# A change to a kernel

A Trainium2 kernel in raw Bass. Each change is traced through the code before it is run; then its result is given, and at the end why.

## The kernel

This version passes the check below. Parts that the changes do not touch are left out, as marked.

~~~python
from contextlib import ExitStack
import concourse.bass as bass
from concourse import mybir
P = 128
D = 64
ALU = mybir.AluOpType
ACT = mybir.ActivationFunctionType
F32 = mybir.dt.float32
F16 = mybir.dt.float16
BF16 = mybir.dt.bfloat16
I32 = mybir.dt.int32
AX_X = mybir.AxisListType.X
EPS = 1e-5
SLOPE = 0.2
# ... lines 15 to 17 left out
INV_SQRT2 = 0.7071067811865476
X_BOUND = float(D) ** 0.5
def gnn_stack(nc, x, adj, w_gat0, w_gat0_t, a_gat0, w0, b0, wa, ba, wh_t, bh, wo_t, bo, gamma, beta,
              w_gat3, w_gat3_t, a_gat3, out):
    B, N, _ = x.shape
    T = N // P
    H = bh.shape[0]
    HALF = N // 2
    TD = T * D
# ... lines 27 to 32 stand in the diff
        def ps(name, shape, dt=F32):
            return ctx.enter_context(nc.psum_tensor(name, shape, dt))
        def sem(name):
            return ctx.enter_context(nc.semaphore(name))
        X = sb("X", [P, B * TD])
        mask_t = sb("mask_t", [P, T, N], BF16)
# ... lines 39 to 45 stand in the diff
        wh = sb("wh", [P, H, D])
        wo = sb("wo", [P, 2, D])
# ... lines 48 to 51 left out
        wa_bc = sb("wa_bc", [P, D])
        ba_bc = sb("ba_bc", [P, D])
        w0_c = sb("w0_c", [P, 1])
        b0_c = sb("b0_c", [P, 1])
        rng_z = sb("rng_z", [P, 2])
        rng_abs = sb("rng_abs", [P, 2])
        rng_log = sb("rng_log", [P, 2])
        pair_lift = sb("pair_lift", [P, 1])
        shift_bc = sb("shift_bc", [P, D])
        ln_sum = sb("ln_sum", [P, T])
        ln_mean = sb("ln_mean", [P, T])
# ... lines 63 to 68 stand in the diff
        h_t = sb("h_t", [P, 2, HALF])
        V = sb("V", [P, 3, T, D + 2])
        ring = sb("ring", [P, NW, N])
        accs = sb("accs", [P, T, D + 1])
        recip = sb("recip", [P, T])
        o = sb("o", [P, TD])
# ... lines 75 to 80 left out
        below = sb("below", [P, TD])
        z_t = sb("z_t", [P, 2, N])
# ... lines 83 to 89 left out
        EV_both = sb("EV_both", [P, 4 * TD])
        EV = EV_both[:, 0:2 * TD].rearrange("p (t n) -> p t n", t=T)
        EV_rest = EV_both[:, 2 * TD:4 * TD].rearrange("p (t n) -> p t n", t=T)
        parts = sb("parts", [P, 2, 3, T, 2 * D], BF16)
        FA = sb("FA", [P, 2, 2, N], F16)
        hi = sb("hi", [P, 2, HALF], F16)
        lo = sb("lo", [P, 2, HALF], F16)
        sq = sb("sq", [P, TD])
# ... lines 98 to 101 left out
        z = EV_both[:, :].rearrange("p (t n) -> p t n", t=T)
        z2, on_xc, leaky, on_y = relu_z, sp_log, score, zt
        on_sum = sb("on_sum", [P, T])
        on_mean = sb("on_mean", [P, T])
# ... lines 106 to 112 stand in the diff
        AX_both = ps("AX", [P, 2, HALF])
        AX = [AX_both[:, k, :] for k in range(2)]
        def tiles(ap):
            return ap.rearrange("p (t d) -> p t d", t=T)
        def x_of(b):
            return tiles(X[:, bass.ds(b * TD, TD)])
        def cols(ap):
            return ap.unsqueeze(2).broadcast_to([P, T, D])
        def chans(ap):
            return ap.unsqueeze(1).broadcast_to([P, T, D])
        def acc_of(t):
            return ACC[:, t // 4, (t % 4) * (D + 1):(t % 4 + 1) * (D + 1)]
        acc_all = ACC[:, :, 0:4 * (D + 1)].rearrange("p a (t n) -> p a t n", t=4)
# ... lines 126 to 132 stand in the diff
            (w_gat_t[:, 0, :], w_gat0_t), (w_gat_t[:, 1, :], w_gat3_t),
            (a_gat[:, 0, :], a_gat0), (a_gat[:, 1, :], a_gat3),
            (wh[0:D, :, :], wh_t), (wh[D:P, :, :], wh_t), (wo[:, :, :], wo_t.rearrange("(c k) d -> k c d", c=2)),
            (bh_bc[:, :, :], bh.partition_broadcast(P)), (bo_bc[:, :], bo.partition_broadcast(P)),
            (gamma_bc[:, :], gamma.partition_broadcast(P)), (beta_bc[:, :], beta.partition_broadcast(P)),
            (wa_bc[:, :], wa.partition_broadcast(P)), (ba_bc[:, :], ba.partition_broadcast(P)),
# ... lines 139 to 145 stand in the diff
        ident_zeroed = sem("ident_zeroed")
        consts_dve = sem("consts_dve")
        ident_made = sem("ident_made")
        consts_made = sem("consts_made")
        mask_row_made = sem("mask_row_made")
        mask_turned = sem("mask_turned")
        mask_copied = sem("mask_copied")
        self_copied = sem("self_copied")
        self_made = sem("self_made")
        wg_full = sem("wg_full")
# ... lines 156 to 161 stand in the diff
        ax_full = [sem("ax_full0"), sem("ax_full1")]
        ax_free = [sem("ax_free0"), sem("ax_free1")]
# ... lines 164 to 183 left out
        x_done = [sem(f"x_done{layer}") for layer in range(4)]
# ... lines 185 to 210 left out
        on_pool = sem("on_pool")
        def wait(eng, s, value):
            if not isinstance(value, int) or value > 0:
                eng.wait_ge(s, value)
        def exists(b):
            return 0 <= b < B
        TILE0 = {0: 0, 2: B * T, 3: B * T * (2 + H)}
# ... lines 218 to 223 stand in the diff
        for b in range(B):
            kinds = [("head", 0), ("head", 1)] + ([("out", None)] if b else []) + [("head", 2), ("head", 3)]
# ... lines 226 to 229 left out
        def is_head(u, h):
            return u is not None and u["kind"] == "head" and u["h"] == h
# ... lines 232 to 237 left out
        AX_AT = {}
# ... lines 239 to 280 left out
        for u in UNITS[:-1]:
# ... lines 282 to 285 left out
            if is_head(u, 0) and u["b"] > 0:
                place_pair("Z", u["b"] - 1, 2)
            if is_head(u, 2) and u["b"] + 1 < B:
                place_norm(2, u["b"] + 1)
            if is_head(u, 3):
                place_pair("Z", u["b"], 0)
        place_pair("Z", B - 1, 2)
        place_values(LAST)
# ... lines 294 to 299 stand in the diff
                if k == B - 2:
# ... lines 301 to 305 left out
        @block.sync
# ... lines 307 to 317 stand in the diff
                sp.wait_ge(hi_made, u["n"] + 1)
                for half in range(2):
                    cols_of = slice(half * HALF, (half + 1) * HALF)
                    own = slice(half * D, (half + 1) * D)
                    sp.dma_start(FA[0:D, par, 0, cols_of], hi[own, par, :]).then_inc(moved, 16)
                    sp.dma_start(FA[D:P, par, 1, cols_of], hi[own, par, :]).then_inc(moved, 16)
                sp.wait_ge(lo_made, u["n"] + 1)
                for half in range(2):
                    cols_of = slice(half * HALF, (half + 1) * HALF)
                    own = slice(half * D, (half + 1) * D)
                    sp.dma_start(FA[D:P, par, 0, cols_of], lo[own, par, :]).then_inc(moved, 16)
                    sp.dma_start(FA[0:D, par, 1, cols_of], lo[own, par, :]).then_inc(moved, 16)
            ov = out.rearrange("b (t p) d -> p b t d", p=P)
            for b in range(B):
                sp.wait_ge(x_done[3], b + 1)
                sp.dma_start(ov[:, b], Xv[:, b]).then_inc(out_written, 16)
            sp.wait_ge(out_written, 16 * B)
        @block.gpsimd
        def _(pool):
# ... lines 337 to 341 left out
            pool.tensor_copy(ident_bf[:, :], ident[:, :]).then_inc(ident_made, 1)
# ... lines 343 to 362 stand in the diff
                pool.tensor_tensor(y, by_half(tiles(ln_xc[:, :])), by_half(cols(ln_rstd[:, :])), ALU.mult)\
                    .then_inc(ln_pool, 1)
            def y_is_read(job):
                k, n = job
                pool.wait_ge(ax_full[k], n + 1)
            def add_diagonal(jt):
                blk = slice(jt * P, (jt + 1) * P)
                pool.wait_ge(mask_copied, T)
                pool.tensor_copy(mask_self_t[:, jt, :], mask_t[:, jt, :]).then_inc(self_copied, 1)
# ... lines 372 to 375 left out
            def gat_divide(layer, b):
                n = G0[layer] + b
                pool.wait_ge(gat_recip, n + 1)
                wait(pool, x_done[layer], b)
                pool.tensor_tensor(tiles(o[:, :]), accs[:, :, 1:D + 1], cols(recip[:, :]), ALU.mult).then_inc(gat_o, 1)
            def gat_add(layer, b):
                if layer == 0:
                    pool.wait_ge(elu_made, b + 1)
# ... lines 384 to 395 stand in the diff
                pool.wait_ge(gat_v_copied, n + 1)
# ... lines 397 to 417 stand in the diff
                        add_diagonal(cur - 2)
# ... lines 419 to 424 left out
            def channel_step(k, par):
                b = k + 4
                if exists(b):
                    wait(pool, ch_zt, b)
                    if b == 0:
                        y_is_read(AX_AT["T", 0, B - 1])
                    ln_scale(1, b)
                b = k + 2
                if exists(b):
                    pool.wait_ge(ch_feat, b + 1)
                    wait(pool, ch_e, b)
# ... lines 436 to 452 left out
            def out_center(n):
                pool.wait_ge(on_dve, 4 * n + 2)
                pool.tensor_tensor(tiles(on_xc[:, :]), tiles(z2[:, :]), cols(on_mean[:, :]), ALU.subtract)\
                    .then_inc(on_pool, 1)
                pool.wait_ge(on_pool, 6 * n + 1)
                pool.tensor_tensor(ln_sq[:, :], on_xc[:, :], on_xc[:, :], ALU.mult).then_inc(on_pool, 1)
            def values(u):
                own = V[:, u["n"] % 3, :, 1:D + 1]
                bias = bo_bc[:, :] if u["kind"] == "out" else bh_bc[:, u["h"], :]
                pool.wait_ge(v_copied, u["n"] + 1)
                pool.tensor_tensor(own, own, chans(bias), ALU.add).then_inc(v_made, 1)
            def divide(u):
                dst = tiles(z2[:, :]) if u["kind"] == "out" else z[:, :, u["h"] * D:(u["h"] + 1) * D]
                pool.wait_ge(z_epi, 3 * u["n"] + 2)
                pool.tensor_tensor(dst, tiles(leaky[:, :]), cols(recip[:, :]), ALU.mult).then_inc(z_epi, 1)
            def dot_unit(u):
# ... lines 469 to 473 left out
                if is_head(u, 3) and b > 0:
                    out_scale(b - 1)
                if is_head(u, 0) and b + 1 < B:
                    ln_center(2, b + 1)
# ... lines 478 to 485 stand in the diff
                divide(UNITS[LAST["n"] - 1])
                values(LAST)
                divide(LAST)
                out_center(B - 1)
# ... lines 490 to 496 stand in the diff
                pool.wait_ge(on_pool, 6 * n + 4)
                pool.tensor_tensor(tiles(on_y[:, :]), tiles(on_y[:, :]), chans(gamma_bc[:, :]), ALU.mult)\
                    .then_inc(on_pool, 1)
                pool.wait_ge(on_pool, 6 * n + 5)
                pool.tensor_tensor(tiles(on_y[:, :]), tiles(on_y[:, :]), chans(beta_bc[:, :]), ALU.add)\
                    .then_inc(on_pool, 1)
# ... lines 503 to 507 left out
        def _(act):
# ... lines 509 to 524 stand in the diff
                act.activation(h_t[:, b % 2, :], AX[k][:, :], ACT.Relu).then_inc(h_ready, 1)
                act.wait_ge(h_ready, H0[layer] + b + 1)
                act.sem_inc(ax_free[k], 1)
            def copy_acc(through=ACT.Copy):
                act.activation(accs_4d, acc_all, through).then_inc(acc_copied, 1)
            def gat_sums(layer, b):
# ... lines 531 to 533 left out
                wait(act, gat_o, G0[layer] + b)
                copy_acc(ACT.Relu if layer == 3 else ACT.Copy)
            def gat_below(b):
                act.wait_ge(gat_o, b + 1)
                act.activation(below[:, :], o[:, :], ACT.Relu, scale=-1.0).then_inc(elu_below, 1)
                act.wait_ge(elu_below, b + 1)
                act.activation(below[:, :], below[:, :], ACT.Exp, scale=-1.0).then_inc(elu_exp, 1)
            def gat_factors(layer, b):
                n, par, buf = G0[layer] + b, b % 2, gat_buf(b)
                for half in range(2):
                    k, at = AX_AT["GV", layer, b, half]
                    act.wait_ge(ax_full[k], at + 1)
                act.activation(halves_of(V[:, buf, :, 1:D + 1]), V_FULL, ACT.Copy).then_inc(gat_v_copied, 1)
# ... lines 547 to 550 left out
                act.activation(V[:, buf, :, 0], f2[:, par, :], ACT.Exp, bias=node_bias[:, par:par + 1], scale=SLOPE)\
                    .then_inc(node_made, 1)
                act.activation(pair_q[:, par, :], f2[:, par, :], ACT.Exp, bias=pair_bias[:, par:par + 1],
                               scale=1.0 - SLOPE).then_inc(pair_made, 1)
                act.wait_ge(f1_full, n + 1)
                act.activation(S[par][:, :], S[par][:, :], ACT.Relu, bias=f2_peak[:, par:par + 1])\
                    .then_inc(gain_clamped, 1)
# ... lines 558 to 568 stand in the diff
                    if cur + 1 < B:
# ... lines 570 to 580 left out
            def channel_step(k, par):
                b = k + 1
                if exists(b):
                    act.wait_ge(ch_ev, b + 1)
                    wait(act, ch_full, b - 1)
                    act.activation(parts[:, 1 - par, 0], EV[:, :, :], ACT.Copy).then_inc(ch_p1, 1)
                b = k + 3
                if exists(b):
                    act.wait_ge(ch_zt, b + 1)
                    act.activation(az[:, :], zt[:, :], ACT.Abs, bias=b0_c[:, :]).then_inc(ch_az, 1)
                    act.wait_ge(ch_az, b + 1)
                    act.activation(sp_log[:, :], az[:, :], ACT.Exp, scale=-1.0).then_inc(ch_exp, 1)
                    act.wait_ge(ch_exp, b + 1)
                    act.activation(sp_log[:, :], sp_log[:, :], ACT.Ln, bias=1.0).then_inc(ch_log, 1)
                b = k + 1
                if exists(b):
                    act.wait_ge(ch_r1, b + 1)
                    act.activation(parts[:, 1 - par, 1], EV_rest[:, :, :], ACT.Copy).then_inc(ch_p2, 1)
                b = k + 2
                if exists(b):
                    act.wait_ge(ch_score, b + 1)
                    wait(act, ch_r1, b)
                    act.activation(EV[:, :, D:2 * D], tiles(score[:, :]), ACT.Exp).then_inc(ch_e, 1)
# ... lines 604 to 618 left out
            def values(u):
# ... lines 620 to 624 left out
                act.activation(halves_of(V[:, u["n"] % 3, :, 1:D + 1]), V_FULL, ACT.Copy).then_inc(v_copied, 1)
# ... lines 626 to 629 left out
            def features(u):
# ... lines 631 to 634 left out
                act.activation(hi[:, buf_of(u), :], AX[k][:, :], ACT.Copy).then_inc(hi_made, 1)
# ... lines 636 to 677 left out
        @block.vector
# ... lines 679 to 720 stand in the diff
                dve.tensor_scalar(ln_ve[:, :], ln_var[:, :], 1.0 / D, EPS, ALU.mult, ALU.add).then_inc(ln_dve, 1)
            def gat_weights(layer, b, jt):
                m, par = TILE0[layer] + T * b + jt, b % 2
                if jt == 0:
                    dve.wait_ge(pair_made, G0[layer] + b + 1)
                    dve.wait_ge(gain_made, G0[layer] + b + 1)
                wait(dve, pv_done, m - NW + 1)
                dve.scalar_tensor_tensor(out=ring[:, jt, :], in0=S[par][:, :], scalar=pair_q[:, par, jt:jt + 1],
                                         in1=mask_t[:, jt, :], op0=ALU.max, op1=ALU.mult).then_inc(weight_done, 1)
            def node_max(layer, b):
                n, par = G0[layer] + b, b % 2
                for half in range(2):
                    k, at = AX_AT["GF", layer, b, half]
                    dve.wait_ge(ax_full[k], at + 1)
                wait(dve, pair_made, n - 1)
# ... lines 736 to 740 left out
                dve.tensor_reduce(f2_max[:, :], f2[:, par, :], AX_X, ALU.max).then_inc(f2_maxed, 1)
            def node_peak(layer, b):
# ... lines 743 to 745 left out
                dve.tensor_reduce(f2_peak[:, par:par + 1], AX[k][:, 0:P], AX_X, ALU.max).then_inc(f2_biased, 1)
                dve.wait_ge(f2_biased, 3 * n + 1)
                dve.sem_inc(ax_free[k], 1)
                dve.tensor_scalar(node_bias[:, par:par + 1], f2_peak[:, par:par + 1], -SLOPE, NODE_LIFT,
                                  ALU.mult, ALU.add).then_inc(f2_biased, 1)
                dve.tensor_scalar(pair_bias[:, par:par + 1], f2_peak[:, par:par + 1], SLOPE - 1.0, PAIR_LIFT,
                                  ALU.mult, ALU.add).then_inc(f2_biased, 1)
            def gat_reciprocal(layer, b):
                n = G0[layer] + b
                dve.wait_ge(acc_copied, UNIT0[layer] + b + 1)
                dve.reciprocal(recip[:, :], accs[:, :, 0]).then_inc(gat_recip, 1)
            def gat_elu(b):
                dve.wait_ge(elu_exp, b + 1)
# ... lines 759 to 783 stand in the diff
                            gat_elu(cur - 1)
# ... lines 785 to 790 left out
                    gat_elu(B - 1)
            def channel_step(k, par):
                b = k + 3
                if exists(b):
                    dve.wait_ge(ln_pool, 4 * (B + b) + 4)
                    wait(dve, ch_az, b)
                    dve.tensor_scalar(zt[:, :], ln_y[:, :], 0.0, w0_c[:, :], ALU.max, ALU.mult).then_inc(ch_zt, 1)
                    dve.wait_ge(ch_zt, b + 1)
                    dve.tensor_scalar(relu_z[:, :], zt[:, :], b0_c[:, :], 0.0, ALU.add, ALU.max).then_inc(ch_relu, 1)
                b = k + 4
                if exists(b):
                    ln_var_of(1, b)
                b = k + 1
                if exists(b):
                    dve.wait_ge(ch_p1, b + 1)
                    dve.tensor_tensor(EV_rest[:, :, :], EV[:, :, :], parts[:, 1 - par, 0], ALU.subtract)\
                        .then_inc(ch_r1, 1)
                b = k + 5
                if exists(b):
                    ln_mean_of(1, b)
                b = k + 3
                if exists(b):
                    dve.wait_ge(ch_log, b + 1)
                    dve.wait_ge(ch_relu, b + 1)
                    wait(dve, ch_ev, b - 1)
                    dve.tensor_tensor(feat[:, 1 - par, :], relu_z[:, :], sp_log[:, :], ALU.add).then_inc(ch_feat, 1)
# ... lines 817 to 822 left out
                if exists(b):
                    wait(dve, x_done[0], B)
                    sums = S[1 - par][:, :].rearrange("p (t n) -> p t n", t=T)
                    dve.wait_ge(ch_full, b + 1)
                    dve.reciprocal(tiles(ch_rden[:, :]), sums[:, :, D:2 * D]).then_inc(ch_recip, 1)
                    dve.wait_ge(ch_recip, b + 1)
                    dve.tensor_tensor(tiles(o[:, :]), sums[:, :, 0:D], tiles(ch_rden[:, :]), ALU.mult).then_inc(ch_o, 1)
                    dve.wait_ge(ch_o, b + 1)
                    dve.tensor_tensor(x_of(b), x_of(b), tiles(o[:, :]), ALU.add).then_inc(x_done[1], 1)
# ... lines 832 to 839 left out
            def epilogue(u):
                dve.wait_ge(acc_copied, UNIT0[2] + u["n"] + 1)
                dve.reciprocal(recip[:, :], accs[:, :, D]).then_inc(z_epi, 1)
                dve.scalar_tensor_tensor(out=tiles(leaky[:, :]), in0=accs[:, :, 0:D], scalar=SLOPE,
                                         in1=accs[:, :, 0:D], op0=ALU.mult, op1=ALU.max).then_inc(z_epi, 1)
            def feature_rest(u):
# ... lines 846 to 848 left out
                dve.tensor_tensor(lo[:, par, :], AX[k][:, :], hi[:, par, :], ALU.subtract).then_inc(lo_made, 1)
                dve.wait_ge(lo_made, u["n"] + 1)
                dve.sem_inc(ax_free[k], 1)
            def norms(u):
                n = 3 * u["n"]
                dve.wait_ge(sq_made, u["n"] + 1)
                dve.tensor_reduce(norm2[:, :], tiles(sq[:, :]), AX_X, ALU.add).then_inc(bound_dve, 1)
                dve.wait_ge(bound_dve, n + 1)
                dve.tensor_reduce(norm2_max[:, :], norm2[:, :], AX_X, ALU.max).then_inc(bound_dve, 1)
            def bias(u):
# ... lines 859 to 861 left out
                dve.tensor_reduce(norm2_all[:, :], AX[k][:, 0:P], AX_X, ALU.max).then_inc(ax_free[k], 1)
# ... lines 863 to 865 left out
            def out_mean(n):
                dve.wait_ge(z_epi, 3 * next(u["n"] for u in UNITS if u["kind"] == "out" and u["b"] == n) + 3)
                dve.tensor_reduce(on_sum[:, :], tiles(z2[:, :]), AX_X, ALU.add).then_inc(on_dve, 1)
                dve.wait_ge(on_dve, 4 * n + 1)
                dve.tensor_scalar(on_mean[:, :], on_sum[:, :], 1.0 / D, None, ALU.mult).then_inc(on_dve, 1)
            def out_var(n):
                dve.wait_ge(on_pool, 6 * n + 2)
                dve.tensor_reduce(on_var[:, :], tiles(ln_sq[:, :]), AX_X, ALU.add).then_inc(on_dve, 1)
                dve.wait_ge(on_dve, 4 * n + 3)
                dve.tensor_scalar(on_ve[:, :], on_var[:, :], 1.0 / D, EPS, ALU.mult, ALU.add).then_inc(on_dve, 1)
            def out_add(n):
                dve.wait_ge(on_pool, 6 * n + 6)
                dve.tensor_tensor(x_of(n), x_of(n), tiles(on_y[:, :]), ALU.add).then_inc(x_done[2], 1)
            def dot_unit(u, jt):
                b, nxt = u["b"], after(u)
                if jt == 0 and is_head(u, 3) and b > 0:
# ... lines 882 to 888 left out
                if jt == 4 and nxt:
                    bias(nxt)
                if jt == 6 and is_head(u, 0) and b + 1 < B:
# ... lines 892 to 899 stand in the diff
                norms(u)
                feature_rest(u)
            def dot_layer():
                bias(UNITS[0])
                for u in UNITS:
# ... lines 905 to 907 left out
                    if u["n"] + 2 == len(UNITS):
                        epilogue(u)
                        features(LAST)
                        bias(LAST)
# ... lines 912 to 922 left out
        def _(pe):
            pe.wait_ge(const_in, 16 * len(consts))
            for layer in range(2):
                for c in range(2):
                    last = pe.matmul(AX[0][c * CUT:(c + 1) * CUT, 2 * layer:2 * layer + 2], w_gat_t[:, layer, :],
# ... lines 928 to 949 stand in the diff
                last.then_inc(ax_full[k], 1)
            def node_tiles(b, t, half, c):
                return h_t[half * D:(half + 1) * D, b % 2, t * P + c * CUT:t * P + (c + 1) * CUT]
            def spread(k, column):
                for c in range(2):
                    last = pe.matmul(AX[k][c * CUT:(c + 1) * CUT, 0:P], column.broadcast_to([P, CUT]), ident[:, :],
                                     start=True, stop=True, skip_group_check=True)
                last.then_inc(ax_full[k], 1)
            def weigh(n, jt, values):
                pe.wait_ge(weight_done, n + 1)
                for t in range(T):
                    for c in range(2):
                        rows = slice(c * CUT, (c + 1) * CUT)
                        last = pe.matmul(acc_of(t)[rows, :], ring[:, jt, t * P + c * CUT:t * P + (c + 1) * CUT],
# ... lines 964 to 966 left out
            def gat_sums(layer, b, jt):
                n, buf = G0[layer] + b, gat_buf(b)
                if jt == 0:
                    pe.wait_ge(v_scaled, n + 1)
                    wait(pe, acc_copied, UNIT0[layer] + b)
# ... lines 972 to 985 left out
            def gat_nodes(layer, b):
# ... lines 987 to 999 left out
                elif layer == 3:
                    pe.wait_ge(exp_done, T * len(UNITS))
                for half in range(2):
                    own = slice(half * D, (half + 1) * D)
                    for c in range(2):
                        last = pe.matmul(S[par][c * CUT:(c + 1) * CUT, half * HALF:(half + 1) * HALF],
                                         w_gat[own, w, D:D + 1].broadcast_to([D, CUT]), h_t[own, par, :],
                                         start=True, stop=True, skip_group_check=True)
                last.then_inc(f1_full, 1)
            def spread_peak(layer, b):
# ... lines 1010 to 1023 stand in the diff
                        if jt == 0 and cur + 1 < B:
# ... lines 1025 to 1031 left out
            def channel_step(k, par):
# ... lines 1033 to 1037 left out
                wait(pe, x_done[1], k - 1)
# ... lines 1039 to 1045 left out
            def dots(m):
# ... lines 1047 to 1050 left out
                if m < 2:
                    pe.wait_ge(x_done[1], B - 1 + jt)
# ... lines 1053 to 1101 left out
            def features(u):
# ... lines 1103 to 1105 left out
                for i in chunks:
                    for half in range(2):
                        own = slice(half * D, (half + 1) * D)
# ... lines 1109 to 1181 left out
~~~

## The check

Each version is built for the chip and then run in the instruction-level simulator with its race detector on. The run must end, and the outputs must be finite and agree with the reference within bounds. A version can fail by a data race, a semaphore race, a deadlock, NaN or inf, wrong values, a read of memory that it has not written, or a refusal by the build. The simulator fills memory that was never written with NaN and refuses most reads of bytes that still belong to an earlier tile.

## Change 1, to the kernel above

~~~diff
--- before.py
+++ after.py
@@ -27,6 +27,7 @@
     NW = 8
     CUT = P // 2
     LAG = 3
+    EARLY = 4
     with ExitStack() as ctx:
         def sb(name, shape, dt=F32):
             return ctx.enter_context(nc.sbuf_tensor(name, shape, dt))
@@ -39,7 +40,7 @@
         mask_self_t = sb("mask_self_t", [P, T, N], BF16)
         ident = sb("ident", [P, P])
         ident_bf = sb("ident_bf", [P, P], BF16)
-        neg_half = sb("neg_half", [P, T])
+        neg_half = sb("neg_half", [P, EARLY * T])
         w_gat = sb("w_gat", [P, 2, D + 2])
         w_gat_t = sb("w_gat_t", [D, 2, D])
         a_gat = sb("a_gat", [D, 2, 2])
@@ -63,6 +64,10 @@
         ln_var = sb("ln_var", [P, T])
         ln_ve = sb("ln_ve", [P, T])
         ln_rstd = sb("ln_rstd", [P, T])
+        st_mean = sb("st_mean", [P, 2, B * T])
+        st_ve = sb("st_ve", [P, 2, B * T])
+        st_rstd = sb("st_rstd", [P, 2, B * T])
+        st_x = sb("st_x", [P, 2, TD])
         ln_xc = sb("ln_xc", [P, TD])
         ln_sq = sb("ln_sq", [P, TD])
         ln_y = sb("ln_y", [P, TD])
@@ -106,7 +111,7 @@
         on_var = sb("on_var", [P, T])
         on_ve = sb("on_ve", [P, T])
         on_rstd = sb("on_rstd", [P, T])
-        adj_rows = EV_both[:, 0:2 * N].bitcast(I32).rearrange("p (k n) -> p k n", k=2)
+        adj_rows = ring[:, :, :].bitcast(I32)
         mask_row = FA[:, 0, :, :].bitcast(BF16)
         S = [ps("S0", [P, N]), ps("S1", [P, N])]
         ACC = ps("ACC", [P, 2, HALF])
@@ -126,7 +131,7 @@
         V_FULL = AX_both[:, :, 0:T // 2 * D].rearrange("p h (t d) -> p h t d", t=T // 2)
         def halves_of(ap):
             return ap.rearrange("p (h t) d -> p h t d", h=2)
-        MT = [S[k][:, 0:N // 2].bitcast(BF16) for k in range(2)]
+        MT = [ACC[:, k, :].bitcast(BF16) for k in range(2)]
         consts = [
             (w_gat[0:D, 0, 0:D], w_gat0), (w_gat[D:P, 0, 0:D], w_gat0),
             (w_gat[0:D, 1, 0:D], w_gat3), (w_gat[D:P, 1, 0:D], w_gat3),
@@ -139,7 +144,7 @@
             (w0_c[:, :], w0.partition_broadcast(P)), (b0_c[:, :], b0.partition_broadcast(P)),
         ]
         accs_4d = accs[:, :, :].rearrange("p (a t) n -> p a t n", a=2)
-        x_in = sem("x_in")
+        x_in = [sem(f"x_in{b}") for b in range(B)]
         const_in = sem("const_in")
         adj_in = [sem(f"adj_in{t}") for t in range(T)]
         out_written = sem("out_written")
@@ -156,6 +161,11 @@
         wg_copied = sem("wg_copied")
         range_dve = sem("range_dve")
         range_act = sem("range_act")
+        st_mean_made = sem("st_mean_made")
+        st_squared = sem("st_squared")
+        st_var_made = sem("st_var_made")
+        st_rstd_made = sem("st_rstd_made")
+        y_made = sem("y_made")
         ln_dve = sem("ln_dve")
         ln_pool = sem("ln_pool")
         h_ready = sem("h_ready")
@@ -218,6 +228,10 @@
         UNIT0 = {0: 0, 2: B, 3: B * (2 + H)}
         H0 = {0: 0, 2: B, 3: 2 * B}
         G0 = {0: 0, 3: B}
+        def stat_of(ap, layer, b, count=1):
+            return ap[:, layer // 3, b * T:(b + count) * T]
+        def rstd_at(layer, b):
+            return max(b - EARLY + 2, 1) if layer == 0 else B - EARLY + 2 + b
         def gat_buf(b):
             return 2 * (b % 2)
         UNITS = []
@@ -294,6 +308,10 @@
         place_features(LAST)
         place_bound(LAST)
         place_gat(3)
+        def late_stats(layer, cur):
+            if layer == 0:
+                return cur + EARLY if cur + EARLY < B else None
+            return {1: B - 2, 3: B - 1}.get(cur)
         STEPS_BESIDE = {1: -5, 2: -4, 4: -3, 5: -2, 7: -1}
         def channel_layer(step, first_norm, first_unit):
             for k in range(B + 1):
@@ -307,11 +325,12 @@
         def _(sp):
             xv = x.rearrange("b (t p) d -> p b t d", p=P)
             Xv = X[:, :].rearrange("p (b t d) -> p b t d", b=B, t=T)
-            for b in range(B):
-                sp.dma_start(Xv[:, b], xv[:, b]).then_inc(x_in, 16)
+            for b in range(EARLY):
+                sp.dma_start(Xv[:, b], xv[:, b]).then_inc(x_in[b], 16)
             for t in range(T):
-                wait(sp, mask_row_made, t - 1)
-                sp.dma_start(adj_rows[:, t % 2, :], adj[t * P:(t + 1) * P, :]).then_inc(adj_in[t], 16)
+                sp.dma_start(adj_rows[:, t, :], adj[t * P:(t + 1) * P, :]).then_inc(adj_in[t], 16)
+            for b in range(EARLY, B):
+                sp.dma_start(Xv[:, b], xv[:, b]).then_inc(x_in[b], 16)
             for u in UNITS:
                 par = buf_of(u)
                 moved = features_in[par]
@@ -343,20 +362,51 @@
             pool.memset(neg_half[:, :], -0.5).then_inc(consts_made, 1)
             for k in range(3):
                 pool.memset(V[:, k, :, D + 1:D + 2], 1.0).then_inc(consts_made, 1)
-            pool.wait_ge(const_in, 16 * len(consts))
             pool.wait_ge(consts_made, 4)
-            pool.wait_ge(x_in, 16 * B)
+            def stat_center(layer, b):
+                n = G0[layer] + b
+                sx = st_x[:, n % 2, :]
+                wait(pool, st_var_made, 2 * n - 2)
+                pool.wait_ge(st_mean_made, 2 * n + 2)
+                pool.tensor_tensor(tiles(sx), x_of(b), cols(stat_of(st_mean, layer, b)), ALU.subtract)\
+                    .then_inc(st_squared, 1)
+                pool.wait_ge(st_squared, 2 * n + 1)
+                pool.tensor_tensor(sx, sx, sx, ALU.mult).then_inc(st_squared, 1)
+            def stat_rstd(layer, b, count=1):
+                pool.wait_ge(st_var_made, 2 * (G0[layer] + b + count))
+                pool.tensor_tensor(stat_of(st_rstd, layer, b, count), stat_of(st_ve, layer, b, count),
+                                   neg_half[:, 0:count * T], ALU.pow).then_inc(st_rstd_made, 1)
+            def gat_norm(layer, b):
+                n = G0[layer] + b
+                if layer == 0:
+                    pool.wait_ge(x_in[b], 16)
+                pool.wait_ge(st_rstd_made, rstd_at(layer, b))
+                wait(pool, y_made, 2 * n)
+                if layer == 3 and b == 0:
+                    pool.wait_ge(ln_pool, 4 * 2 * B)
+                pool.tensor_tensor(tiles(ln_xc[:, :]), x_of(b), cols(stat_of(st_mean, layer, b)), ALU.subtract)\
+                    .then_inc(y_made, 1)
+                if b > 0:
+                    y_is_read(AX_AT["T", layer, b - 1])
+                elif layer == 3:
+                    y_is_read(AX_AT["T", 2, B - 1])
+                pool.wait_ge(y_made, 2 * n + 1)
+                pool.tensor_tensor(ln_y[:, :].rearrange("p (q h d) -> p h q d", q=T // 2, h=2),
+                                   halves_of(tiles(ln_xc[:, :])), halves_of(cols(stat_of(st_rstd, layer, b))), ALU.mult)\
+                    .then_inc(y_made, 1)
             def ln_center(layer, b):
-                n = layer * B + b
+                n = (layer - 1) * B + b
                 wait(pool, ln_pool, 4 * n)
+                if n == 0:
+                    pool.wait_ge(y_made, 2 * B)
                 pool.wait_ge(ln_dve, 4 * n + 2)
                 pool.tensor_tensor(tiles(ln_xc[:, :]), x_of(b), cols(ln_mean[:, :]), ALU.subtract).then_inc(ln_pool, 1)
                 pool.wait_ge(ln_pool, 4 * n + 1)
                 pool.tensor_tensor(ln_sq[:, :], ln_xc[:, :], ln_xc[:, :], ALU.mult).then_inc(ln_pool, 1)
             def ln_scale(layer, b):
-                n = layer * B + b
+                n = (layer - 1) * B + b
                 pool.wait_ge(ln_dve, 4 * n + 4)
-                pool.tensor_tensor(ln_rstd[:, :], ln_ve[:, :], neg_half[:, :], ALU.pow).then_inc(ln_pool, 1)
+                pool.tensor_tensor(ln_rstd[:, :], ln_ve[:, :], neg_half[:, 0:T], ALU.pow).then_inc(ln_pool, 1)
                 pool.wait_ge(ln_pool, 4 * n + 3)
                 y = tiles(ln_y[:, :]) if layer == 1 else ln_y[:, :].rearrange("p (q h d) -> p h q d", q=T // 2, h=2)
                 by_half = (lambda ap: ap) if layer == 1 else halves_of
@@ -384,12 +434,6 @@
                 else:
                     pool.wait_ge(gat_o, B + b + 1)
                 pool.tensor_tensor(x_of(b), x_of(b), tiles(o[:, :]), ALU.add).then_inc(x_done[layer], 1)
-            def gat_scale(layer, b):
-                if b > 0:
-                    y_is_read(AX_AT["T", layer, b - 1])
-                elif layer == 3:
-                    y_is_read(AX_AT["T", 2, B - 1])
-                ln_scale(layer, b)
             def node_values(layer, b):
                 n, buf = G0[layer] + b, gat_buf(b)
                 own = V[:, buf, :, 1:D + 1]
@@ -397,21 +441,26 @@
                 pool.wait_ge(node_made, n + 1)
                 pool.tensor_tensor(own, own, cols(V[:, buf, :, 0]), ALU.mult).then_inc(v_scaled, 1)
             def gat_layer(layer):
-                for b in range(2):
-                    ln_center(layer, b)
-                    gat_scale(layer, b)
-                ln_center(layer, 2)
+                if layer == 0:
+                    for b in range(EARLY):
+                        stat_center(0, b)
+                    stat_rstd(0, 0, EARLY)
+                gat_norm(layer, 0)
+                gat_norm(layer, 1)
                 node_values(layer, 0)
-                gat_scale(layer, 2)
+                gat_norm(layer, 2)
                 for cur in range(B):
-                    if cur + 3 < B:
-                        ln_center(layer, cur + 3)
+                    late = late_stats(layer, cur)
+                    if late is not None:
+                        stat_center(layer, late)
                     if cur + 1 < B:
                         node_values(layer, cur + 1)
                     if cur > 0:
                         gat_divide(layer, cur - 1)
                     if cur + 3 < B:
-                        gat_scale(layer, cur + 3)
+                        gat_norm(layer, cur + 3)
+                    if late is not None:
+                        stat_rstd(layer, late)
                     if cur > 0 and (layer == 3 or cur < B - 1):
                         gat_add(layer, cur - 1)
                     if layer == 0 and 2 <= cur < 2 + T:
@@ -478,8 +527,12 @@
                 if is_head(u, 1) and b + 1 < B:
                     y_is_read(AX_AT["T", 2, b])
                     ln_scale(2, b + 1)
+                if is_head(u, 1) and b > 1:
+                    stat_center(3, b - 2)
                 if is_head(u, 2) and b > 0:
                     out_center(b - 1)
+                if is_head(u, 3) and b > 1:
+                    stat_rstd(3, b - 2)
             def dot_layer():
                 for u in UNITS[:-1]:
                     dot_unit(u)
@@ -490,7 +543,7 @@
                 out_scale(B - 1)
             def out_scale(n):
                 pool.wait_ge(on_dve, 4 * n + 4)
-                pool.tensor_tensor(on_rstd[:, :], on_ve[:, :], neg_half[:, :], ALU.pow).then_inc(on_pool, 1)
+                pool.tensor_tensor(on_rstd[:, :], on_ve[:, :], neg_half[:, 0:T], ALU.pow).then_inc(on_pool, 1)
                 pool.wait_ge(on_pool, 6 * n + 3)
                 pool.tensor_tensor(tiles(on_y[:, :]), tiles(on_xc[:, :]), cols(on_rstd[:, :]), ALU.mult)\
                     .then_inc(on_pool, 1)
@@ -509,16 +562,6 @@
             nc.scalar.preload_act_table_set("natural_log_exp_and_others")
             for dst, src in consts:
                 act.dma_start(dst, src).then_inc(const_in, 16)
-            for t in range(T):
-                act.wait_ge(mask_turned, t + 1)
-                act.activation(mask_t[:, :, t * P:(t + 1) * P], MT[t % 2][:, :].rearrange("p (j i) -> p j i", j=T),
-                               ACT.Copy).then_inc(mask_copied, 1)
-            act.wait_ge(range_dve, 2)
-            act.activation(rng_abs[:, :], rng_z[:, :], ACT.Abs, bias=b0_c[:, :]).then_inc(range_act, 1)
-            act.wait_ge(range_act, 1)
-            act.activation(rng_log[:, :], rng_abs[:, :], ACT.Exp, scale=-1.0).then_inc(range_act, 1)
-            act.wait_ge(range_act, 2)
-            act.activation(rng_log[:, :], rng_log[:, :], ACT.Ln, bias=1.0).then_inc(range_act, 1)
             def h_relu(layer, b):
                 k, at = AX_AT["T", layer, b]
                 act.wait_ge(ax_full[k], at + 1)
@@ -558,11 +601,30 @@
                 act.wait_ge(gain_clamped, n + 1)
                 act.activation(S[par][:, :], S[par][:, :], ACT.Exp, bias=pair_lift[:, :], scale=SLOPE - 1.0)\
                     .then_inc(gain_made, 1)
+            def mask_copy(t):
+                act.wait_ge(mask_turned, t + 1)
+                act.activation(mask_t[:, :, t * P:(t + 1) * P], MT[t % 2].rearrange("p (j i) -> p j i", j=T),
+                               ACT.Copy).then_inc(mask_copied, 1)
+            def ranges():
+                act.wait_ge(range_dve, 2)
+                act.activation(rng_abs[:, :], rng_z[:, :], ACT.Abs, bias=b0_c[:, :]).then_inc(range_act, 1)
+                act.wait_ge(range_act, 1)
+                act.activation(rng_log[:, :], rng_abs[:, :], ACT.Exp, scale=-1.0).then_inc(range_act, 1)
+                act.wait_ge(range_act, 2)
+                act.activation(rng_log[:, :], rng_log[:, :], ACT.Ln, bias=1.0).then_inc(range_act, 1)
             def gat_layer(layer):
+                if layer == 0:
+                    ranges()
                 h_relu(layer, 0)
                 gat_factors(layer, 0)
                 h_relu(layer, 1)
+                if layer == 0:
+                    for t in range(2):
+                        mask_copy(t)
                 h_relu(layer, 2)
+                if layer == 0:
+                    for t in range(2, T):
+                        mask_copy(t)
                 for cur in range(B):
                     if cur > 0:
                         gat_sums(layer, cur - 1)
@@ -679,42 +741,58 @@
         def _(dve):
             dve.memset(pair_lift[:, :], PAIR_LIFT).then_inc(consts_dve, 1)
             dve.memset(sq[:, 0:1], 0.0).then_inc(consts_dve, 1)
-            for t in range(T):
+            def mask_rows(t):
                 dve.wait_ge(adj_in[t], 16)
                 wait(dve, mask_turned, t - 1)
-                dve.tensor_scalar(mask_row[:, t % 2, :], adj_rows[:, t % 2, :], 0, None, ALU.is_gt)\
-                    .then_inc(mask_row_made, 1)
-            dve.wait_ge(const_in, 16 * len(consts))
-            dve.wait_ge(wg_full, 1)
-            for layer in range(2):
-                dve.tensor_copy(w_gat[:, layer, D:D + 2], AX[0][:, 2 * layer:2 * layer + 2]).then_inc(wg_copied, 1)
-            dve.tensor_scalar(w0_c[:, :], w0_c[:, :], INV_SQRT2, None, ALU.mult).then_inc(range_dve, 1)
-            dve.wait_ge(range_dve, 1)
-            dve.memset(rng_z[:, 0:1], 0.0)
-            dve.tensor_scalar(rng_z[:, 1:2], w0_c[:, :], X_BOUND, None, ALU.mult).then_inc(range_dve, 1)
-            dve.wait_ge(range_dve, 2)
-            dve.wait_ge(range_act, 1)
-            dve.tensor_scalar(rng_z[:, :], rng_z[:, :], b0_c[:, :], 0.0, ALU.add, ALU.max).then_inc(range_dve, 1)
-            dve.wait_ge(range_act, 3)
-            dve.wait_ge(range_dve, 3)
-            dve.tensor_tensor(rng_z[:, :], rng_z[:, :], rng_log[:, :], ALU.add).then_inc(range_dve, 1)
-            dve.wait_ge(range_dve, 4)
-            dve.tensor_tensor(rng_z[:, 0:1], rng_z[:, 0:1], rng_z[:, 1:2], ALU.add).then_inc(range_dve, 1)
-            dve.wait_ge(range_dve, 5)
-            dve.tensor_scalar(shift_bc[:, :], wa_bc[:, :], rng_z[:, 0:1], -0.5, ALU.mult, ALU.mult)\
-                .then_inc(range_dve, 1)
-            dve.wait_ge(range_dve, 6)
-            dve.tensor_tensor(shift_bc[:, :], shift_bc[:, :], ba_bc[:, :], ALU.add).then_inc(range_dve, 1)
-            dve.wait_ge(x_in, 16 * B)
+                dve.tensor_scalar(mask_row[:, t % 2, :], adj_rows[:, t, :], 0, None, ALU.is_gt).then_inc(mask_row_made, 1)
+            def attention_columns():
+                dve.wait_ge(const_in, 16 * len(consts))
+                dve.wait_ge(wg_full, 1)
+                for layer in range(2):
+                    dve.tensor_copy(w_gat[:, layer, D:D + 2], AX[0][:, 2 * layer:2 * layer + 2]).then_inc(wg_copied, 1)
+            def ranges():
+                dve.tensor_scalar(w0_c[:, :], w0_c[:, :], INV_SQRT2, None, ALU.mult).then_inc(range_dve, 1)
+                dve.wait_ge(range_dve, 1)
+                dve.memset(rng_z[:, 0:1], 0.0)
+                dve.tensor_scalar(rng_z[:, 1:2], w0_c[:, :], X_BOUND, None, ALU.mult).then_inc(range_dve, 1)
+                dve.wait_ge(range_dve, 2)
+                dve.wait_ge(range_act, 1)
+                dve.tensor_scalar(rng_z[:, :], rng_z[:, :], b0_c[:, :], 0.0, ALU.add, ALU.max).then_inc(range_dve, 1)
+                dve.wait_ge(range_act, 3)
+                dve.wait_ge(range_dve, 3)
+                dve.tensor_tensor(rng_z[:, :], rng_z[:, :], rng_log[:, :], ALU.add).then_inc(range_dve, 1)
+                dve.wait_ge(range_dve, 4)
+                dve.tensor_tensor(rng_z[:, 0:1], rng_z[:, 0:1], rng_z[:, 1:2], ALU.add).then_inc(range_dve, 1)
+                dve.wait_ge(range_dve, 5)
+                dve.tensor_scalar(shift_bc[:, :], wa_bc[:, :], rng_z[:, 0:1], -0.5, ALU.mult, ALU.mult)\
+                    .then_inc(range_dve, 1)
+                dve.wait_ge(range_dve, 6)
+                dve.tensor_tensor(shift_bc[:, :], shift_bc[:, :], ba_bc[:, :], ALU.add).then_inc(range_dve, 1)
+            def stat_mean(layer, b):
+                n, own = G0[layer] + b, stat_of(st_mean, layer, b)
+                if layer == 0:
+                    dve.wait_ge(x_in[b], 16)
+                else:
+                    dve.wait_ge(x_done[2], b + 1)
+                dve.tensor_reduce(own, x_of(b), AX_X, ALU.add).then_inc(st_mean_made, 1)
+                dve.wait_ge(st_mean_made, 2 * n + 1)
+                dve.tensor_scalar(own, own, 1.0 / D, None, ALU.mult)\
+                    .then_inc(st_mean_made, 1)
+            def stat_var(layer, b):
+                n, own = G0[layer] + b, stat_of(st_ve, layer, b)
+                dve.wait_ge(st_squared, 2 * n + 2)
+                dve.tensor_reduce(own, tiles(st_x[:, n % 2, :]), AX_X, ALU.add).then_inc(st_var_made, 1)
+                dve.wait_ge(st_var_made, 2 * n + 1)
+                dve.tensor_scalar(own, own, 1.0 / D, EPS, ALU.mult, ALU.add)\
+                    .then_inc(st_var_made, 1)
             def ln_mean_of(layer, b):
-                n = layer * B + b
-                if layer > 0:
-                    dve.wait_ge(x_done[layer - 1], b + 1)
+                n = (layer - 1) * B + b
+                dve.wait_ge(x_done[layer - 1], b + 1)
                 dve.tensor_reduce(ln_sum[:, :], x_of(b), AX_X, ALU.add).then_inc(ln_dve, 1)
                 dve.wait_ge(ln_dve, 4 * n + 1)
                 dve.tensor_scalar(ln_mean[:, :], ln_sum[:, :], 1.0 / D, None, ALU.mult).then_inc(ln_dve, 1)
             def ln_var_of(layer, b):
-                n = layer * B + b
+                n = (layer - 1) * B + b
                 dve.wait_ge(ln_pool, 4 * n + 2)
                 dve.tensor_reduce(ln_var[:, :], tiles(ln_sq[:, :]), AX_X, ALU.add).then_inc(ln_dve, 1)
                 dve.wait_ge(ln_dve, 4 * n + 3)
@@ -759,25 +837,36 @@
                 dve.scalar_tensor_tensor(out=o[:, :], in0=below[:, :], scalar=-1.0, in1=o[:, :],
                                          op0=ALU.add, op1=ALU.max).then_inc(elu_made, 1)
             def gat_layer(layer):
-                ln_mean_of(layer, 0)
-                ln_var_of(layer, 0)
-                ln_mean_of(layer, 1)
+                if layer == 0:
+                    stat_mean(0, 0)
+                    stat_mean(0, 1)
+                    for b in range(EARLY):
+                        stat_var(0, b)
+                        if b + 2 < EARLY:
+                            stat_mean(0, b + 2)
+                    attention_columns()
+                    ranges()
                 node_max(layer, 0)
                 node_peak(layer, 0)
-                ln_var_of(layer, 1)
-                ln_mean_of(layer, 2)
-                ln_var_of(layer, 2)
+                if layer == 0:
+                    for t in range(2):
+                        mask_rows(t)
                 node_max(layer, 1)
                 node_peak(layer, 1)
+                if layer == 0:
+                    for t in range(2, T):
+                        mask_rows(t)
+                    dve.wait_ge(mask_copied, T)
                 for cur in range(B):
+                    late = late_stats(layer, cur)
                     for jt in range(T):
                         gat_weights(layer, cur, jt)
-                        if jt == 0 and cur + 3 < B:
-                            ln_mean_of(layer, cur + 3)
+                        if jt == 0 and late is not None:
+                            stat_mean(layer, late)
                         if jt == 2 and cur > 0:
                             gat_reciprocal(layer, cur - 1)
-                        if jt == 3 and cur + 3 < B:
-                            ln_var_of(layer, cur + 3)
+                        if jt == 3 and late is not None:
+                            stat_var(layer, late)
                         if jt == 4 and cur + 2 < B:
                             node_max(layer, cur + 2)
                         if jt == 6 and cur > 0 and layer == 0:
@@ -892,8 +981,12 @@
                     ln_mean_of(2, b + 1)
                 if jt == 6 and is_head(u, 0) and b > 1:
                     out_add(b - 2)
+                if jt == 5 and is_head(u, 1) and b > 1:
+                    stat_mean(3, b - 2)
                 if jt == 6 and is_head(u, 1) and b + 1 < B:
                     ln_var_of(2, b + 1)
+                if jt == 2 and is_head(u, 3) and b > 1:
+                    stat_var(3, b - 2)
                 if jt == 6 and is_head(u, 2) and b > 0:
                     out_mean(b - 1)
             def features(u):
@@ -928,22 +1021,23 @@
                                      a_gat[:, layer, :], start=True, stop=True, skip_group_check=True)
             last.then_inc(wg_full, 1)
             pe.wait_ge(ident_made, 2)
-            for t in range(T):
+            pe.wait_ge(consts_made, 4)
+            def turn_mask(t):
                 pe.wait_ge(mask_row_made, t + 1)
                 wait(pe, mask_copied, t - 1)
                 for jt in range(T):
                     last = pe.transpose(MT[t % 2][:, jt * P:(jt + 1) * P],
                                         mask_row[:, t % 2, jt * P:(jt + 1) * P], ident_bf[:, :])
                 last.then_inc(mask_turned, 1)
-            pe.wait_ge(wg_copied, 2)
-            pe.wait_ge(consts_made, 4)
-            pe.wait_ge(mask_copied, T)
             def take_bank(job):
                 k, at = job
                 wait(pe, ax_free[k], at)
                 return k
             def turn_norm(layer, b):
-                pe.wait_ge(ln_pool, 4 * (layer * B + b) + 4)
+                if layer == 2:
+                    pe.wait_ge(ln_pool, 4 * (B + b) + 4)
+                else:
+                    pe.wait_ge(y_made, 2 * (G0[layer] + b) + 2)
                 k = take_bank(AX_AT["T", layer, b])
                 for q in range(T // 2):
                     last = pe.transpose(AX[k][:, q * P:(q + 1) * P], ln_y[:, q * P:(q + 1) * P], ident[:, :])
@@ -1010,14 +1104,22 @@
                 pe.wait_ge(f2_maxed, G0[layer] + b + 1)
                 spread(take_bank(AX_AT["GN", layer, b]), f2_max[:, 0:1])
             def gat_layer(layer):
+                if layer == 0:
+                    pe.wait_ge(wg_copied, 2)
                 turn_norm(layer, 0)
                 gat_peak(layer, 0)
                 spread_peak(layer, 0)
                 gat_nodes(layer, 0)
                 turn_norm(layer, 1)
+                if layer == 0:
+                    for t in range(2):
+                        turn_mask(t)
                 gat_peak(layer, 1)
                 spread_peak(layer, 1)
                 turn_norm(layer, 2)
+                if layer == 0:
+                    for t in range(2, T):
+                        turn_mask(t)
                 for cur in range(B):
                     for jt in range(T):
                         gat_sums(layer, cur, jt)
~~~

### Trace

1. Hunks in order.
- `EARLY = 4`; `neg_half` grows to `[P, EARLY * T]`.
- New `st_mean`, `st_ve`, `st_rstd` `[P, 2, B*T]` and `st_x` `[P, 2, TD]`.
- `adj_rows` moves from `EV_both` to `ring`; `MT` moves from `S` to `ACC`.
- `x_in` becomes one semaphore per batch; `st_*` semaphores and `y_made` are added.
- `stat_of`, `rstd_at`, `late_stats` are added.
- SP loads X for four batches, then all adjacency rows without waits, then the rest of X.
- Pool: `stat_center`, `stat_rstd`, `gat_norm` replace `ln_center`/`gat_scale` in layers 0 and 3; `ln_center` and `ln_scale` use `n = (layer - 1) * B + b`.
- ACT: mask copies and ranges move into `gat_layer(0)`.
- DVE: `mask_rows`, `attention_columns`, `ranges`, `stat_mean`, `stat_var`; `ln_mean_of`/`ln_var_of` are renumbered.
- Dot layer: statistics for layer 3 are slotted in.
- PE: `turn_mask` moves into `gat_layer(0)`; `turn_norm` waits on `ln_pool` or `y_made`.

2. Shapes. `EV_both` held `2*N` in `4*TD` words and `acc_of` uses two groups of four tiles, so T = 8, N = 1024. `ring` is `[P, 8, 1024]` fp32, so the I32 view holds eight adjacency rows at `adj_rows[:, t, :]`. `ACC[:, k, :]` is 512 fp32, one 2 KiB bank, or 1024 bf16 values, which is what `MT[t % 2]` needs. `neg_half[:, 0:count * T]` with count 4 is 32 columns, exactly its width.

3. Can gat weights overwrite `ring` while mask rows are still read? `gat_weights(0, 0, 0)` follows `dve.wait_ge(mask_copied, T)`. Eight copies need eight `mask_turned`, which need eight `mask_row_made`, so every read of `adj_rows` is complete. The same wait covers the read of `mask_t`. Closed.

4. Mask slots. Row t writes `mask_row[:, t % 2]` after `mask_turned >= t - 1`, so turn t-2 is done. `turn_mask(t)` waits `mask_copied >= t - 1`, so copy t-2 has left that `ACC` bank. PE's first accumulation in `ACC` comes after `weight_done`, hence after all eight copies. No bank collision there. The start flags of `weigh` are left out, though a group over a bank with older contents already occurs from the second batch on.

5. Does the layer 0 prologue block? DVE: mean 0, mean 1, var 0, mean 2, var 1, mean 3, var 2, var 3. Pool `stat_center(0, 2)` waits `st_var_made >= 2`, given by var 0, and `st_mean_made >= 6`, given by mean 2. `stat_rstd(0, 0, 4)` waits for 8, reached after var 3. `ranges` on ACT and DVE exchange `range_dve` 2, `range_act` 1 and 3, as their order allows. PE turns masks 0 and 1 after `turn_norm(0, 1)`; DVE makes those rows after `node_peak(0, 0)`, which depends on no mask. Masks 2 to 7 follow `turn_norm(0, 2)` on PE and `h_relu(0, 2)` on ACT, and Pool's `gat_norm(0, 2)` needs ACT's first factors and PE's `turn_norm(0, 1)`, which both come before those masks. No cycle.

6. `rstd_at`. Layer 0: b = 0..3 gives 1; b = 4 gives 2; b = B-1 gives B-3, the total of one joint step and B-4 single ones. Layer 3: b = 0 gives B-2, the next count. The counts agree.

7. Late statistics in layer 3. Batch B-2 is finished on Pool at cur 1 and batch B-1 at cur 3, after that trip's `gat_norm(layer, cur + 3)`. Batch B-1 is normalised at cur = B-4, so the order needs B-4 > 3, that is B >= 8. B is not printed; with B = 8 it holds (B-1 = 7 is normalised at cur 4). This stays conditional. Where `out_add(B-2)` and `out_add(B-1)` are called is left out.

8. Renumbering of `ln_pool`: are all its readers moved along? Before, `ln_center` and `ln_scale` counted `n = layer * B + b`, with four increments per batch, so layer 1 batch b ended at `4 * (B + b) + 4`. After, layer 0 no longer touches `ln_pool` (it uses `st_squared`, `st_rstd_made`, `y_made`), and layer 1 has n = b, ending at `4 * b + 4`. Layer 1 as a whole ends at 4B.
Readers:
- `turn_norm` for layer 2 waits `4 * (B + b) + 4`, and layer 2 has n = B + b. Agrees.
- `gat_norm(3, 0)` waits `4 * 2 * B`. Agrees with two layers.
- `ln_var_of` waits `4 * n + 2` with the new n. Agrees.
- DVE `channel_step`, in no hunk: `dve.wait_ge(ln_pool, 4 * (B + b) + 4)` before `zt` is made from `ln_y`. This is the layer 1 value under the old numbering.

9. Following that wait with b = 0. Take B = 8: DVE waits for `ln_pool >= 36`. Pool's `ln_center(1, 0)` and `ln_scale(1, 0)` bring it to 4. Pool's next `ln_scale(1, 1)` stands behind `wait(pool, ch_zt, b)` with b = 1, and `ch_zt` is incremented only by the `tensor_scalar` after the blocked DVE wait. `ln_center(1, 1)` can add two, to 6, if its mean has been issued. `ln_center(1, 2)` would need `ln_pool >= 4 * 2 = 8`, which needs `ln_scale(1, 1)`. So the value stops at 6 or below, and 36 is never reached.

10. Could another source raise `ln_pool`? The printed increments are in `ln_center` and `ln_scale` only; `gat_norm` increments `y_made`. Layer 2 increments come from Pool's later `dot_unit` work, behind the channel layer on the same in-order queue. Even with all layer 1 work done the count is 32, below 36. Nothing skips the wait: `exists(0)` holds at k = -3, and `channel_layer` must process batch 0 for `x_done[1]`.

11. What happens beside it: ACT waits `ch_zt` for `az`, Pool waits `ch_zt`, PE waits later channel products, SP waits `hi_made`. No engine can release DVE.

12. Ranking. The prologue, `ring` and `ACC` reuse close by their waits. The layer 3 order depends on B and comes later. The stale threshold in DVE's `channel_step` is met first, at the first channel batch, on every schedule. The forecast is a hang in layer 1, with DVE waiting on a count that Pool cannot produce.

Verdict before the run: it deadlocks (chance of passing: 3 in 100).

### Result

The version deadlocked.

~~~text
DeadlockException: Deadlock detected!
simulate(): machine quiescent with 58 timeline(s) still parked — deadlock:
  core 0 I-1321: parked on SemWait { wait: SyncWait { sync_type: semaphore, id: 175, ant_name: Some("ch_zt"), wait_mode: sem_ge_imm, wait_value: Some(1), wait_reg: None }, receive_overhead_ns: 8 }
  core 0 I-14571: parked on SemWait { wait: SyncWait { sync_type: semaphore, id: 163, ant_name: Some("weight_done"), wait_mode: sem_ge_imm, wait_value: Some(126), wait_reg: None }, receive_overhead_ns: 29 }
  core 0 I-3013: parked on SemWait { wait: SyncWait { sync_type: semaphore, id: 175, ant_name: Some("ch_zt"), wait_mode: sem_ge_imm, wait_value: Some(1), wait_reg: None }, receive_overhead_ns: 8 }
[cut]
~~~

## Trying a fix

Steps 8 and 9 found it: I-1321 and I-3013 wait for `ch_zt` 1 behind DVE's stale `ln_pool` threshold; `weight_done` 126 on I-14571 likely belongs to the queue behind it. The printed message is cut. The wait needs `4 * b + 4`; other printed readers agree.

~~~diff
--- before.py
+++ after.py
@@ -882,5 +882,5 @@
                 b = k + 3
                 if exists(b):
-                    dve.wait_ge(ln_pool, 4 * (B + b) + 4)
+                    dve.wait_ge(ln_pool, 4 * b + 4)
                     wait(dve, ch_az, b)
                     dve.tensor_scalar(zt[:, :], ln_y[:, :], 0.0, w0_c[:, :], ALU.max, ALU.mult).then_inc(ch_zt, 1)
~~~

Layer 1 batch b ends `ln_scale` at `4 * b + 4`, so DVE reads `ln_y` exactly once it is complete, and Pool's next overwrite still waits for `ch_zt`. The threshold adds no space and no increments. The remaining risk is a reader of `ln_pool` in left-out lines with the old numbering, or a fault in the layer 3 statistics that the deadlock hid; the printed counts there agree, so a pass is likely. Chance of passing: 87 in 100.

The patched version passed the check.

The pass confirms that `4 * b + 4` ends the deadlock: the patch cures the fault, adds no order beyond `ln_y` being complete and gives up no part of the change. It was not run on a chip. "The queue behind it" is PE's, since the printed wait on `weight_done` stands in `weigh`. No other printed reader of `ln_pool` needs mending.

## Why change 1 failed

A wait must use the numbering its producer counts in. The rule comes from the code: a semaphore holds only a count, and nothing ties a threshold to a layer. Before the change, layer 0's own 4B increments on `ln_pool` made DVE's threshold right. By the code a chip would hang too, since no increment can reach the old threshold (not run).

The trace in hindsight. The forecast was right. Step 8 decided it by checking the printed readers of `ln_pool` one by one; step 9 followed the circle.
- Step 11, "PE waits later channel products": `weight_done` is awaited in PE's `weigh`, and value 126 means tile 125 = 8 * 15 + 5, so PE is likely still in layer 0's batch 15, at jt 5. That points to B = 16.
- Step 12, "a hang in layer 1": the blocked wait is layer 1 work, but it is likely issued beside layer 0's last batch. The caller using `STEPS_BESIDE` is left out.
- Step 10, "Layer 2 increments come from Pool's later `dot_unit` work": the printed calls there serve batch `b + 1`, so batch 0's are likely issued through `channel_layer`'s `first_norm`. They need `x_done[1]`, which lies behind the blocked wait, so the conclusion stands.

Step 9's 36 took B = 8 as an example; with B = 16 it is 68, and the bound 4B < 4B + 4 holds for any B. B = 16 also meets step 7's B >= 8. The patched version keeps the late statistics and the `ring` and `ACC` reuse, so those doubts close in the simulator.

To carry over. When a change adds or removes increments on a counting semaphore, recompute every wait whose threshold counts them, including those in functions that the diff does not touch.
